# A change to a kernel

A Trainium2 kernel in Tile. Each change is traced through the code before it is run; then its result is given, and at the end why.

## The inputs

The reference program's inputs, by name, type and shape:

~~~text
L0_attn_x: float32 [8, 256, 128]
L0_attn_W_q: float32 [128, 128]
L0_attn_W_k: float32 [128, 128]
L0_attn_W_v: float32 [128, 128]
L0_ffn_Wr1: float32 [128, 64]
L0_ffn_br1: float32 [64]
L0_ffn_ln_scale: float32 [64]
L0_ffn_ln_bias: float32 [64]
L0_ffn_Wr2: float32 [64, 8]
L0_ffn_br2: float32 [8]
L0_ffn_W1: float32 [8, 128, 1024]
L0_ffn_b1: float32 [8, 1024]
L0_ffn_W2: float32 [8, 512, 128]
L0_ffn_b2: float32 [8, 128]
L1_attn_conv1_w: float32 [512, 1, 5]
L1_attn_conv1_b: float32 [512]
L1_attn_conv2_w: float32 [128, 4, 5]
L1_attn_conv2_b: float32 [128]
L1_attn_ln0_g: float32 [128]
L1_attn_ln0_b: float32 [128]
L1_attn_Wq: float32 [4, 128, 128]
L1_attn_bq: float32 [4, 128]
L1_attn_Wk: float32 [4, 128, 128]
L1_attn_bk: float32 [4, 128]
L1_attn_Wv: float32 [4, 128, 128]
L1_attn_bv: float32 [4, 128]
L1_attn_lnA_g: float32 [4, 128]
L1_attn_lnA_b: float32 [4, 128]
L1_attn_W1: float32 [128, 512]
L1_attn_b1: float32 [512]
L1_attn_W2: float32 [512, 128]
L1_attn_b2: float32 [128]
L1_attn_ln2_g: float32 [128]
L1_attn_ln2_b: float32 [128]
L1_ffn_w1_w: float32 [512, 128]
L1_ffn_w1_s: float32 [512]
L1_ffn_w2_w: float32 [512, 128]
L1_ffn_w2_s: float32 [512]
L1_ffn_h1_w: float32 [512, 512]
L1_ffn_h1_s: float32 [512]
L1_ffn_h2_w: float32 [512, 512]
L1_ffn_h2_s: float32 [512]
L1_ffn_w3_w: float32 [128, 512]
L1_ffn_w3_s: float32 [128]
~~~

## The kernel

This version passes the check below.

~~~python
from contextlib import ExitStack
import numpy as np
import concourse.bass as bass
import concourse.tile as tile
from concourse import mybir
from concourse._compat import with_exitstack
from concourse.masks import make_identity
F32 = mybir.dt.float32
I32 = mybir.dt.int32
AF = mybir.ActivationFunctionType
ALU = mybir.AluOpType
AX = mybir.AxisListType
PSUM = bass.MemoryType.PSUM
P = 128
B, N, D = 8, 256, 128
T = B * N
NB = 4
TB = T // NB
NT = TB // P
BB = TB // N
E, F = 8, 512
FC = F // P
R = 64
L, NH = 4, 16
HD = D // NH
J, KW = 4, 5
PADN = N + KW - 1
_COLS = [
    ("b1", E * 2 * FC), ("b2", E), ("conv1_w", J * KW), ("conv1_b", J), ("conv2_w", J * KW), ("conv2_b", 1),
    ("bq", L), ("fb1", FC), ("fb2", 1), ("w1_s", FC), ("w2_s", FC), ("h1_s", FC), ("h2_s", FC), ("w3_s", 1),
]
_ROWS = [
    ("br1", R), ("br2", E), ("ln0_g", D), ("ln0_b", D), ("lnA_g", L * D), ("lnA_b", L * D),
    ("bkv", L * 2 * D), ("ln2_g", D), ("ln2_b", D),
]
_TABS = [
    ("cosT", N), ("sinT", N), ("cos", N // P * D), ("ssin", N // P * D), ("rot", D), ("heads", D), ("head", NH), ("rev", E),
]
def _offsets(spec):
    at, found = 0, {}
    for name, n in spec:
        found[name] = (at, at + n)
        at += n
    return found, at
COLS, N_COLS = _offsets(_COLS)
ROWS, N_ROWS = _offsets(_ROWS)
TABS, N_TABS = _offsets(_TABS)
def _tables():
    inv = np.float32(1.0) / np.float32(10000.0) ** (np.arange(0, D, 2, dtype=np.float32) / np.float32(D))
    freqs = np.repeat(np.arange(N, dtype=np.float32)[:, None] * inv[None, :], 2, axis=-1).astype(np.float32)
    cos, sin = np.cos(freqs), np.sin(freqs)
    ssin = sin * np.where(np.arange(D) % 2 == 0, -1.0, 1.0).astype(np.float32)
    rot = np.zeros((D, D), np.float32)
    even = np.arange(0, D, 2)
    rot[even + 1, even] = -1.0
    rot[even, even + 1] = 1.0
    head = (np.arange(D)[:, None] // HD == np.arange(NH)[None, :]).astype(np.float32)
    heads = np.repeat(head, HD, axis=1) / np.float32(N)
    def by_token(a):
        return a.reshape(N // P, P, D).transpose(1, 0, 2).reshape(P, -1)
    parts = {
        "cosT": cos.T, "sinT": sin.T, "cos": by_token(cos), "ssin": by_token(ssin), "rot": rot, "heads": heads,
        "head": head, "rev": np.tile(np.arange(E, 0, -1, dtype=np.float32), (P, 1)),
    }
    tabs = np.concatenate([parts[n] for n, _ in _TABS], axis=1).astype(np.float32)
    sel = np.zeros((E, E, P), np.float32)
    sel[np.arange(E), np.arange(E), :] = 1.0
    return np.ascontiguousarray(tabs), sel
@with_exitstack
def tile_network(ctx: ExitStack, tc: tile.TileContext, a: dict, out: bass.AP):
    nc = tc.nc
    const = ctx.enter_context(tc.tile_pool(name="const", bufs=1))
    stream = ctx.enter_context(tc.tile_pool(name="stream", bufs=12))
    feat = ctx.enter_context(tc.tile_pool(name="feat", bufs=8))
    hidp = ctx.enter_context(tc.tile_pool(name="hid", bufs=3))
    tmpp = ctx.enter_context(tc.tile_pool(name="tmp", bufs=10))
    expp = ctx.enter_context(tc.tile_pool(name="experts", bufs=3))
    small = ctx.enter_context(tc.tile_pool(name="small", bufs=4))
    psp = ctx.enter_context(tc.tile_pool(name="ps", bufs=8, space=PSUM))
    def res():
        return stream.tile([P, NT, D], F32, tag="res", name="res")
    def featT():
        return feat.tile([P, TB], F32, tag="featT", name="featT")
    def hidden():
        return hidp.tile([P, J * BB * PADN], F32, tag="hid", name="hid")
    def tmp():
        return tmpp.tile([P, TB], F32, tag="tmp", name="tmp")
    def ps():
        return psp.tile([P, TB], F32, tag="ps", name="ps")
    def by_tile(ap, n=NT):
        return ap.rearrange("p (i d) -> p i d", i=n)
    def load(shape, src, tag, eng=None):
        t = const.tile(shape, F32, tag=tag, name=tag)
        (eng or nc.sync).dma_start(out=t, in_=src)
        return t
    ident = const.tile([P, P], F32, tag="ident", name="ident")
    make_identity(nc, ident)
    xs = []
    for blk in range(NB):
        x = res()
        nc.sync.dma_start(
            out=x, in_=a["x"][blk * TB : (blk + 1) * TB, :].rearrange("(i p) d -> p i d", p=P)
        )
        xs.append(x)
    wqkv = load([P, 3 * D], a["wqkv"], "wqkv", nc.gpsimd)
    wr1 = load([P, R], a["Wr1"], "wr1", nc.gpsimd)
    wr2 = load([R, E], a["Wr2"], "wr2", nc.gpsimd)
    lnr = load([R, 2], a["lnr"], "lnr", nc.gpsimd)
    cols = load([P, N_COLS], a["cols"], "cols", nc.gpsimd)
    rows = load([P, N_ROWS], a["rows"].partition_broadcast(P), "rows", nc.gpsimd)
    sel = load([E, E, P], a["sel"], "sel", nc.gpsimd)
    tabs = load([P, N_TABS], a["tabs"], "tabs", nc.gpsimd)
    experts = {}
    def load_expert(e):
        w1 = expp.tile([P, 2 * F], F32, tag="w1", name="w1")
        w2 = expp.tile([P, FC, D], F32, tag="w2", name="w2")
        nc.sync.dma_start(out=w1, in_=a["W1"][e])
        nc.sync.dma_start(out=w2, in_=a["W2"][e].rearrange("(c p) d -> p c d", p=P))
        experts[e] = (w1, w2)
    for e in range(2):
        load_expert(e)
    wq = load([P, L, D], a["Wq"].rearrange("l d c -> d l c"), "wq", nc.gpsimd)
    wkv = const.tile([P, L, 2, D], F32, tag="wkv", name="wkv")
    nc.gpsimd.dma_start(out=wkv[:, :, 0, :], in_=a["Wk"].rearrange("l d c -> d l c"))
    nc.gpsimd.dma_start(out=wkv[:, :, 1, :], in_=a["Wv"].rearrange("l d c -> d l c"))
    fw1 = load([P, F], a["fW1"], "fw1", nc.gpsimd)
    fw2 = load([P, FC, D], a["fW2"].rearrange("(c p) d -> p c d", p=P), "fw2", nc.gpsimd)
    g1 = load([P, F], a["w1T"], "g1", nc.gpsimd)
    g2 = load([P, F], a["w2T"], "g2", nc.gpsimd)
    gh1 = load([P, FC, F], a["h1T"].rearrange("(c p) o -> p c o", p=P), "gh1", nc.gpsimd)
    gh2 = load([P, FC, F], a["h2T"].rearrange("(c p) o -> p c o", p=P), "gh2", nc.gpsimd)
    g3 = load([P, FC, D], a["w3T"].rearrange("(c p) o -> p c o", p=P), "g3", nc.gpsimd)
    ones = const.tile([P, P], F32, tag="ones", name="ones")
    nc.gpsimd.memset(ones, 1.0 / N)
    def col(name, i=0):
        at = COLS[name][0] + i
        return cols[:, at : at + 1]
    def row(name, i=0, n=None):
        at, end = ROWS[name]
        n = n or end - at
        return rows[:, at + i * n : at + (i + 1) * n]
    def tab(name):
        return tabs[:, TABS[name][0] : TABS[name][1]]
    diag = const.tile([P, J * KW, P], F32, tag="diag", name="diag")
    for i in range(J * KW):
        nc.gpsimd.tensor_scalar_mul(diag[:, i, :], ident, col("conv1_w", i))
    def rsqrt(src, n, op, scalar):
        v = small.tile([P, n], F32, tag=f"rs_v{n}", name="rs_v")
        nc.vector.tensor_scalar(v, src, scalar, None, op)
        half = small.tile([P, n], I32, tag=f"rs_i{n}", name="rs_i")
        nc.vector.tensor_single_scalar(half, v.bitcast(I32), 1, ALU.logical_shift_right)
        y = small.tile([P, n], F32, tag=f"rs_y{n}", name="rs_y")
        nc.vector.tensor_scalar(y.bitcast(I32), half, -1.0, float(0x5F3759DF), ALU.mult, ALU.add)
        nc.vector.tensor_scalar(v, v, -0.5, None, ALU.mult)
        t = small.tile([P, n], F32, tag=f"rs_t{n}", name="rs_t")
        for _ in range(3):
            nc.vector.tensor_mul(t, y, v)
            nc.vector.tensor_mul(t, t, y)
            nc.vector.scalar_tensor_tensor(y, t, 1.5, y, ALU.add, ALU.mult)
        return y
    def layernorm(dst, src, eps, g=None, b=None):
        width = src.shape[-1]
        stats = small.tile([P, NT, 6], F32, tag="stats", name="stats")
        mv = small.tile([P, NT, 2], F32, tag="mv", name="mv")
        for i in range(NT):
            nc.vector.bn_stats(stats[:, i, :], src[:, i, :])
            nc.vector.bn_aggr(mv[:, i, :], stats[:, i, :])
        rstd = rsqrt(mv[:, :, 1], NT, ALU.add, eps)
        for i in range(NT):
            nc.vector.tensor_scalar(
                dst[:, i, :], src[:, i, :], mv[:, i, 0:1], rstd[:, i : i + 1], ALU.subtract, ALU.mult
            )
        if g is not None:
            shape = [P, NT, width]
            nc.vector.tensor_mul(dst, dst, g.unsqueeze(1).to_broadcast(shape))
            nc.gpsimd.tensor_add(dst, dst, b.unsqueeze(1).to_broadcast(shape))
    def transposed(src):
        p = ps()
        for i in range(NT):
            nc.tensor.transpose(p[:, i * P : (i + 1) * P], src[:, i, :], ident)
        return p
    def to_feat(src):
        p = transposed(src)
        t = featT()
        nc.scalar.copy(t, p)
        return t
    def to_tokens(srcT):
        p = ps()
        for i in range(NT):
            nc.tensor.transpose(p[:, i * P : (i + 1) * P], srcT[:, i * P : (i + 1) * P], ident)
        return by_tile(p)
    def dense(w, src, n_in=1):
        p = ps()
        for c in range(n_in):
            nc.tensor.matmul(p, lhsT=w(c), rhs=src(c), start=(c == 0), stop=(c == n_in - 1))
        return p
    def attention0(x):
        xT = to_feat(x)
        qkv = hidden()[:, : NT * 3 * D].rearrange("p (i s d) -> p i s d", i=NT, s=3)
        sums = small.tile([P, NT, 2], F32, tag="sums", name="sums")
        for i in range(NT):
            p = ps()
            nc.tensor.matmul(p[:, : 3 * D], lhsT=xT[:, i * P : (i + 1) * P], rhs=wqkv, start=True, stop=True)
            nc.scalar.copy(qkv[:, i].rearrange("p s d -> p (s d)"), p[:, : 3 * D])
        sq = hidden()[:, : NT * 2 * D].rearrange("p (i s d) -> p i s d", i=NT, s=2)
        for i in range(NT):
            nc.vector.tensor_mul(sq[:, i], qkv[:, i, 0:2, :], qkv[:, i, 0:2, :])
        nc.vector.tensor_reduce(sums, sq, AX.X, ALU.add)
        rn = rsqrt(sums.rearrange("p i s -> p (i s)"), 2 * NT, ALU.max, 1e-24)
        kv = by_tile(tmp())
        for i in range(NT):
            nc.vector.scalar_tensor_tensor(
                kv[:, i, :], qkv[:, i, 1, :], rn[:, 2 * i + 1 : 2 * i + 2], qkv[:, i, 2, :], ALU.mult, ALU.mult
            )
        feats = ps()
        tiles = NT // BB
        for b in range(BB):
            for i in range(tiles):
                nc.tensor.matmul(
                    feats[:, b * D : (b + 1) * D], lhsT=ones, rhs=kv[:, b * tiles + i, :],
                    start=(i == 0), stop=(i == tiles - 1),
                )
        s = by_tile(tmp())
        for i in range(NT):
            b = i // tiles
            nc.vector.scalar_tensor_tensor(
                s[:, i, :], qkv[:, i, 0, :], rn[:, 2 * i : 2 * i + 1], feats[:, b * D : (b + 1) * D], ALU.mult, ALU.mult
            )
        nc.vector.tensor_add(s, s, x)
        y = res()
        layernorm(y, s, 1e-5)
        return y
    xs = [attention0(x) for x in xs]
    logits = const.tile([P, NB * NT, E], F32, tag="logits", name="logits")
    xTs = [to_feat(x) for x in xs]
    def router(blk):
        p = ps()[:, : NT * R].rearrange("p (i r) -> p i r", i=NT)
        for i in range(NT):
            nc.tensor.matmul(p[:, i, :], lhsT=xTs[blk][:, i * P : (i + 1) * P], rhs=wr1, start=True, stop=True)
        h = tmp()[:, : NT * R].rearrange("p (i r) -> p i r", i=NT)
        nc.vector.tensor_add(h, p, row("br1").unsqueeze(1).to_broadcast([P, NT, R]))
        hn = tmp()[:, : NT * R].rearrange("p (i r) -> p i r", i=NT)
        layernorm(hn, h, 1e-6)
        pT = ps()
        for i in range(NT):
            nc.tensor.transpose(pT[:R, i * P : (i + 1) * P], hn[:, i, :], ident)
        hT = tmp()
        nc.scalar.activation(hT[:R, :], pT[:R, :], AF.Gelu_apprx_tanh, bias=lnr[:, 1:2], scale=lnr[:, 0:1])
        pl = ps()[:, : NT * E].rearrange("p (i e) -> p i e", i=NT)
        for i in range(NT):
            nc.tensor.matmul(pl[:, i, :], lhsT=hT[:R, i * P : (i + 1) * P], rhs=wr2, start=True, stop=True)
        nc.vector.tensor_add(
            logits[:, blk * NT : (blk + 1) * NT, :], pl, row("br2").unsqueeze(1).to_broadcast([P, NT, E])
        )
    for blk in range(NB):
        router(blk)
    NTT = NB * NT
    wide = [P, NTT, E]
    def every(name):
        return const.tile(wide, F32, tag=name, name=name)
    def each(name):
        return const.tile([P, NTT], F32, tag=name, name=name)
    def spread(v):
        return v.unsqueeze(2).to_broadcast(wide)
    probs, key, top1, top2, rest = every("probs"), every("key"), every("top1"), every("top2"), every("rest")
    m0, m1, m2, km, den = each("m0"), each("m1"), each("m2"), each("km"), each("den")
    rev = tab("rev").unsqueeze(1).to_broadcast(wide)
    nc.vector.tensor_reduce(m0, logits, AX.X, ALU.max)
    nc.vector.tensor_sub(probs, logits, spread(m0))
    nc.scalar.activation(probs, probs, AF.Exp)
    nc.vector.tensor_reduce(den, probs, AX.X, ALU.add)
    nc.vector.reciprocal(den, den)
    nc.vector.tensor_mul(probs, probs, spread(den))
    def top(dst, best, src):
        nc.vector.tensor_reduce(best, src, AX.X, ALU.max)
        nc.vector.tensor_tensor(key, src, spread(best), ALU.is_equal)
        nc.vector.tensor_mul(key, key, rev)
        nc.vector.tensor_reduce(km, key, AX.X, ALU.max)
        nc.vector.tensor_tensor(dst, key, spread(km), ALU.is_equal)
    top(top1, m1, probs)
    nc.vector.scalar_tensor_tensor(rest, top1, -2.0, probs, ALU.mult, ALU.add)
    top(top2, m2, rest)
    nc.vector.tensor_add(den, m1, m2)
    nc.vector.reciprocal(den, den)
    nc.vector.tensor_mul(m1, m1, den)
    nc.vector.tensor_mul(m2, m2, den)
    nc.vector.tensor_mul(top1, top1, spread(m1))
    nc.vector.tensor_mul(top2, top2, spread(m2))
    nc.vector.tensor_add(top1, top1, top2)
    maskT = const.tile([E, NB, TB], F32, tag="maskT", name="maskT")
    for blk in range(NB):
        p = ps()
        for i in range(NT):
            nc.tensor.transpose(p[:E, i * P : (i + 1) * P], top1[:, blk * NT + i, :], ident)
        nc.vector.tensor_copy(maskT[:, blk, :], p[:E, :])
    accs = [const.tile([P, TB], F32, tag=f"acc{blk}", name=f"acc{blk}") for blk in range(NB)]
    def expert_in(e, blk):
        w1, _ = experts[e]
        g = hidden()[:, : FC * TB].rearrange("p (c t) -> p c t", c=FC)
        for c in range(FC):
            p2 = dense(lambda _: w1[:, F + c * P : F + (c + 1) * P], lambda _: xTs[blk])
            p1 = dense(lambda _: w1[:, c * P : (c + 1) * P], lambda _: xTs[blk])
            gl = tmp()
            nc.scalar.activation(gl, p2, AF.Gelu_apprx_tanh, bias=col("b1", e * 2 * FC + FC + c))
            nc.vector.scalar_tensor_tensor(g[:, c, :], p1, col("b1", e * 2 * FC + c), gl, ALU.add, ALU.mult)
        return g
    def expert_out(e, blk, g):
        _, w2 = experts[e]
        mp = dense(lambda _: sel[:, e, :], lambda _: maskT[:, blk, :])
        m = tmp()
        nc.scalar.copy(m, mp)
        y = dense(lambda c: w2[:, c, :], lambda c: g[:, c, :], FC)
        if e == 0:
            nc.vector.scalar_tensor_tensor(accs[blk], y, col("b2", e), m, ALU.add, ALU.mult)
        else:
            ym = tmp()
            nc.vector.scalar_tensor_tensor(ym, y, col("b2", e), m, ALU.add, ALU.mult)
            nc.vector.tensor_add(accs[blk], accs[blk], ym)
    pending = None
    for e in range(E):
        if e + 2 < E:
            load_expert(e + 2)
        for blk in range(NB):
            g = expert_in(e, blk)
            if pending is not None:
                expert_out(*pending)
            pending = (e, blk, g)
    expert_out(*pending)
    def finish_experts(blk):
        s = by_tile(tmp())
        nc.vector.tensor_add(s, to_tokens(accs[blk]), xs[blk])
        y = res()
        layernorm(y, s, 1e-5)
        return y
    xs = [finish_experts(blk) for blk in range(NB)]
    def conv(x):
        xp = tmpp.tile([P, BB, PADN], F32, tag="xp", name="xp", bufs=2)
        h1 = hidden().rearrange("p (j b n) -> p j b n", j=J, b=BB)
        for t in (xp, h1):
            nc.gpsimd.memset(t[..., 0:2], 0.0)
            nc.gpsimd.memset(t[..., N + 2 : N + 4], 0.0)
        nc.scalar.copy(xp[:, :, 2 : N + 2], transposed(x).rearrange("p (b n) -> p b n", b=BB))
        for j in range(J):
            p = ps()
            for k in range(KW):
                nc.tensor.matmul(
                    p, lhsT=diag[:, j * KW + k, :], rhs=xp[:, :, k : k + N], start=(k == 0), stop=(k == KW - 1)
                )
            nc.scalar.activation(
                h1[:, j, :, 2 : N + 2], p.rearrange("p (b n) -> p b n", b=BB), AF.Gelu, bias=col("conv1_b", j)
            )
        acc = tmp()
        ab = acc.rearrange("p (b n) -> p b n", b=BB)
        for j in range(J):
            for k in range(KW):
                src, w = h1[:, j, :, k : k + N], col("conv2_w", j * KW + k)
                if j == k == 0:
                    nc.vector.tensor_scalar(ab, src, w, col("conv2_b"), ALU.mult, ALU.add)
                else:
                    nc.vector.scalar_tensor_tensor(ab, src, w, ab, ALU.mult, ALU.add)
        s = by_tile(tmp())
        nc.vector.tensor_add(s, to_tokens(acc), x)
        h = res()
        layernorm(h, s, 1e-12, row("ln0_g"), row("ln0_b"))
        return h
    hs = [conv(x) for x in xs]
    tiles = NT // BB
    per_batch = [P, BB, N]
    def linear_attention(l, h):
        hT = to_feat(h)
        q = tmp()
        nc.scalar.activation(q, dense(lambda _: wq[:, l, :], lambda _: hT), AF.Gelu, bias=col("bq", l))
        nc.gpsimd.tensor_scalar_add(q, q, 0.21)
        qr = tmp()
        qs = tmp()
        cosT = tab("cosT").unsqueeze(1).to_broadcast(per_batch)
        sinT = tab("sinT").unsqueeze(1).to_broadcast(per_batch)
        nc.gpsimd.tensor_mul(qr.rearrange("p (b n) -> p b n", b=BB), q.rearrange("p (b n) -> p b n", b=BB), cosT)
        nc.vector.tensor_mul(
            qs.rearrange("p (b n) -> p b n", b=BB),
            dense(lambda _: tab("rot"), lambda _: q).rearrange("p (b n) -> p b n", b=BB),
            sinT,
        )
        nc.vector.tensor_add(qr, qr, qs)
        kv = hidden()[:, : NT * 2 * D].rearrange("p (i s d) -> p i s d", i=NT, s=2)
        bkv = row("bkv", l, 2 * D).unsqueeze(1).to_broadcast([P, 2, 2 * D])
        for i in range(0, NT, 2):
            p = ps()
            for n in range(2):
                nc.tensor.matmul(
                    p[:, n * 2 * D : (n + 1) * 2 * D], lhsT=hT[:, (i + n) * P : (i + n + 1) * P],
                    rhs=wkv[:, l].rearrange("p s d -> p (s d)"), start=True, stop=True,
                )
            nc.vector.tensor_add(
                kv[:, i : i + 2].rearrange("p i s d -> p i (s d)"), p.rearrange("p (i c) -> p i c", i=2), bkv
            )
        k = tmp()
        nc.scalar.activation(by_tile(k), kv[:, :, 0, :], AF.Gelu)
        kr, ks = tmp(), tmp()
        kb = k.rearrange("p (b n) -> p b n", b=BB)
        cos = tab("cos").unsqueeze(1).to_broadcast(per_batch)
        nc.vector.scalar_tensor_tensor(kr.rearrange("p (b n) -> p b n", b=BB), kb, 0.21, cos, ALU.add, ALU.mult)
        pairs = k.rearrange("p (b n two) -> p b n two", b=BB, two=2)
        outs = ks.rearrange("p (b n two) -> p b n two", b=BB, two=2)
        ssin = tab("ssin").rearrange("p (n two) -> p n two", two=2)
        for side in range(2):
            nc.vector.scalar_tensor_tensor(
                outs[:, :, :, side], pairs[:, :, :, 1 - side], 0.21,
                ssin[:, :, side].unsqueeze(1).to_broadcast([P, BB, N // 2]), ALU.add, ALU.mult,
            )
        nc.gpsimd.tensor_add(kr, kr, ks)
        pm, pkv = ps(), ps()
        for b in range(BB):
            for i in range(tiles):
                t = b * tiles + i
                nc.tensor.matmul(
                    pm[:, b : b + 1], lhsT=k[:, t * P : (t + 1) * P], rhs=ones[:, 0:1],
                    start=(i == 0), stop=(i == tiles - 1),
                )
        for b in range(BB):
            for i in range(tiles):
                t = b * tiles + i
                nc.tensor.matmul(
                    pkv[:, b * D : (b + 1) * D], lhsT=kr[:, t * P : (t + 1) * P], rhs=kv[:, t, 1, :],
                    start=(i == 0), stop=(i == tiles - 1),
                )
        mean = small.tile([P, BB], F32, tag="mean", name="mean")
        nc.vector.tensor_scalar_add(mean, pm[:, :BB], 0.21)
        means = small.tile([P, BB, NH], F32, tag="means", name="means")
        for b in range(BB):
            nc.vector.tensor_scalar_mul(means[:, b, :], tab("head"), mean[:, b : b + 1])
        kvh = tmpp.tile([P, BB, D], F32, tag="kvh", name="kvh", bufs=3)
        nc.vector.tensor_mul(
            kvh, pkv[:, : BB * D].rearrange("p (b d) -> p b d", b=BB),
            tab("heads").unsqueeze(1).to_broadcast([P, BB, D]),
        )
        po, pd = ps(), ps()
        for i in range(NT):
            nc.tensor.matmul(
                pd[:, i * NH : (i + 1) * NH], lhsT=q[:, i * P : (i + 1) * P], rhs=means[:, i // tiles, :],
                start=True, stop=True,
            )
        for i in range(NT):
            nc.tensor.matmul(
                po[:, i * P : (i + 1) * P], lhsT=qr[:, i * P : (i + 1) * P], rhs=kvh[:, i // tiles, :],
                start=True, stop=True,
            )
        z = small.tile([P, NT * NH], F32, tag="z", name="z")
        nc.vector.tensor_scalar_add(z, pd[:, : NT * NH], 1e-6)
        nc.vector.reciprocal(z, z)
        s = tmp()
        nc.vector.tensor_mul(
            s.rearrange("p (h d) -> p h d", d=HD), po.rearrange("p (h d) -> p h d", d=HD),
            z.unsqueeze(2).to_broadcast([P, NT * NH, HD]),
        )
        s = by_tile(s)
        nc.vector.tensor_add(s, s, h)
        y = res()
        layernorm(y, s, 1e-12, row("lnA_g", l, D), row("lnA_b", l, D))
        return y
    for l in range(L):
        hs = [linear_attention(l, h) for h in hs]
    def ffn(h, x):
        hT = to_feat(h)
        f = hidden()[:, : FC * TB].rearrange("p (c t) -> p c t", c=FC)
        for c in range(FC):
            p = dense(lambda _: fw1[:, c * P : (c + 1) * P], lambda _: hT)
            nc.scalar.activation(f[:, c, :], p, AF.Gelu, bias=col("fb1", c))
        p = dense(lambda c: fw2[:, c, :], lambda c: f[:, c, :], FC)
        o = tmp()
        nc.scalar.activation(o, p, AF.Identity, bias=col("fb2"))
        s = by_tile(tmp())
        nc.vector.tensor_add(s, to_tokens(o), h)
        n = by_tile(tmp())
        layernorm(n, s, 1e-12, row("ln2_g"), row("ln2_b"))
        nc.vector.tensor_add(n, n, x)
        y = res()
        layernorm(y, n, 1e-5)
        return y
    xs = [ffn(h, x) for h, x in zip(hs, xs)]
    def gated(x):
        xT = to_feat(x)
        h = hidden()[:, : FC * TB].rearrange("p (c t) -> p c t", c=FC)
        for c in range(FC):
            p1 = dense(lambda _: g1[:, c * P : (c + 1) * P], lambda _: xT)
            p2 = dense(lambda _: g2[:, c * P : (c + 1) * P], lambda _: xT)
            t = tmp()
            nc.scalar.activation(t, p1, AF.Silu, scale=col("w1_s", c))
            nc.vector.scalar_tensor_tensor(h[:, c, :], p2, col("w2_s", c), t, ALU.mult, ALU.mult)
        return h
    def deeper(h, w, scale):
        o = hidden()[:, : FC * TB].rearrange("p (c t) -> p c t", c=FC)
        for c in range(FC):
            p = dense(lambda i: w[:, i, c * P : (c + 1) * P], lambda i: h[:, i, :], FC)
            nc.scalar.activation(o[:, c, :], p, AF.Gelu, scale=col(scale, c))
        return o
    for blk in range(NB):
        h = gated(xs[blk])
        h = deeper(h, gh1, "h1_s")
        h = deeper(h, gh2, "h2_s")
        o = tmp()
        nc.scalar.activation(o, dense(lambda c: g3[:, c, :], lambda c: h[:, c, :], FC), AF.Copy, scale=col("w3_s"))
        s = by_tile(tmp())
        nc.vector.tensor_add(s, to_tokens(o), xs[blk])
        y = res()
        layernorm(y, s, 1e-5)
        nc.sync.dma_start(
            out=out[blk * TB : (blk + 1) * TB, :].rearrange("(i p) d -> p i d", p=P), in_=y
        )
def _laid_out(v):
    def by_col(x):
        return x.reshape(-1, P).T
    cols = {
        "b1": by_col(v["L0_ffn_b1"]), "b2": by_col(v["L0_ffn_b2"]),
        "conv1_w": v["L1_attn_conv1_w"].reshape(P, J * KW), "conv1_b": v["L1_attn_conv1_b"].reshape(P, J),
        "conv2_w": v["L1_attn_conv2_w"].reshape(P, J * KW), "conv2_b": v["L1_attn_conv2_b"].reshape(P, 1),
        "bq": by_col(v["L1_attn_bq"]), "fb1": by_col(v["L1_attn_b1"]), "fb2": by_col(v["L1_attn_b2"]),
        "w1_s": by_col(v["L1_ffn_w1_s"]), "w2_s": by_col(v["L1_ffn_w2_s"]), "h1_s": by_col(v["L1_ffn_h1_s"]),
        "h2_s": by_col(v["L1_ffn_h2_s"]), "w3_s": by_col(v["L1_ffn_w3_s"]),
    }
    rows = {
        "br1": v["L0_ffn_br1"], "br2": v["L0_ffn_br2"], "ln0_g": v["L1_attn_ln0_g"], "ln0_b": v["L1_attn_ln0_b"],
        "lnA_g": v["L1_attn_lnA_g"], "lnA_b": v["L1_attn_lnA_b"],
        "bkv": np.concatenate([v["L1_attn_bk"], v["L1_attn_bv"]], axis=1),
        "ln2_g": v["L1_attn_ln2_g"], "ln2_b": v["L1_attn_ln2_b"],
    }
    tabs, sel = _tables()
    return {
        "x": v["L0_attn_x"].reshape(T, D),
        "wqkv": np.concatenate([v["L0_attn_W_q"].T, v["L0_attn_W_k"].T, v["L0_attn_W_v"].T], axis=1),
        "Wr1": v["L0_ffn_Wr1"], "Wr2": v["L0_ffn_Wr2"],
        "lnr": np.stack([v["L0_ffn_ln_scale"], v["L0_ffn_ln_bias"]], axis=1),
        "cols": np.concatenate([cols[n] for n, _ in _COLS], axis=1),
        "rows": np.concatenate([rows[n].reshape(-1) for n, _ in _ROWS]),
        "sel": sel, "tabs": tabs,
        "W1": v["L0_ffn_W1"], "W2": v["L0_ffn_W2"],
        "Wq": v["L1_attn_Wq"], "Wk": v["L1_attn_Wk"], "Wv": v["L1_attn_Wv"],
        "fW1": v["L1_attn_W1"], "fW2": v["L1_attn_W2"],
        "w1T": v["L1_ffn_w1_w"].T, "w2T": v["L1_ffn_w2_w"].T, "h1T": v["L1_ffn_h1_w"].T,
        "h2T": v["L1_ffn_h2_w"].T, "w3T": v["L1_ffn_w3_w"].T,
    }
def kernel(**inputs):
    import concourse.bacc as _bacc
    from concourse.bass_utils import run_bass_kernel_spmd as _run
    nc = _bacc.Bacc("TRN2", target_bir_lowering=False, num_devices=1)
    arrays, aps = {}, {}
    for name, x in _laid_out({n: np.asarray(x) for n, x in inputs.items()}).items():
        x = np.ascontiguousarray(x)
        arrays[f"in_{name}_dram"] = x
        aps[name] = nc.dram_tensor(f"in_{name}_dram", x.shape, mybir.dt.from_np(x.dtype), kind="ExternalInput").ap()
    out = nc.dram_tensor("out_0_dram", (T, D), F32, kind="ExternalOutput").ap()
    with tile.TileContext(nc) as tc:
        tile_network(tc, aps, out)
    r = _run(nc, [arrays], core_ids=[0])
    return r.results[0]["out_0_dram"].reshape(B, N, D)
~~~

## The check

Each version is built for the chip and then run in the instruction-level simulator with its race detector on. The run must end, and the outputs must be finite and agree with the reference within bounds. A version can fail by a data race, a semaphore race, a deadlock, NaN or inf, wrong values, a read of memory that it has not written, or a refusal by the build. The simulator fills memory that was never written with NaN and refuses most reads of bytes that still belong to an earlier tile. Tile gives a tile its slot at its first write; tiles of one tag take their slots in the order in which the code first writes them, while other ready work may be reordered; a deadlock over slots is found when the kernel is built.

## Change 1, to the kernel above

~~~diff
--- before.py
+++ after.py
@@ -72,11 +72,13 @@
     const = ctx.enter_context(tc.tile_pool(name="const", bufs=1))
     stream = ctx.enter_context(tc.tile_pool(name="stream", bufs=12))
     feat = ctx.enter_context(tc.tile_pool(name="feat", bufs=8))
-    hidp = ctx.enter_context(tc.tile_pool(name="hid", bufs=3))
-    tmpp = ctx.enter_context(tc.tile_pool(name="tmp", bufs=10))
-    expp = ctx.enter_context(tc.tile_pool(name="experts", bufs=3))
-    small = ctx.enter_context(tc.tile_pool(name="small", bufs=4))
+    hidp = ctx.enter_context(tc.tile_pool(name="hid", bufs=4))
+    small = ctx.enter_context(tc.tile_pool(name="small", bufs=6))
     psp = ctx.enter_context(tc.tile_pool(name="ps", bufs=8, space=PSUM))
+    first = ctx.enter_context(ExitStack())
+    once = first.enter_context(tc.tile_pool(name="once", bufs=1))
+    expp = first.enter_context(tc.tile_pool(name="experts", bufs=2))
+    tmpp = first.enter_context(tc.tile_pool(name="tmp", bufs=10))
     def res():
         return stream.tile([P, NT, D], F32, tag="res", name="res")
     def featT():
@@ -89,10 +91,21 @@
         return psp.tile([P, TB], F32, tag="ps", name="ps")
     def by_tile(ap, n=NT):
         return ap.rearrange("p (i d) -> p i d", i=n)
-    def load(shape, src, tag, eng=None):
-        t = const.tile(shape, F32, tag=tag, name=tag)
-        (eng or nc.sync).dma_start(out=t, in_=src)
+    def load(shape, src, tag, pool=const):
+        t = pool.tile(shape, F32, tag=tag, name=tag)
+        nc.gpsimd.dma_start(out=t, in_=src)
         return t
+    def interleaved(chains):
+        chains = list(chains)
+        results, going = [None] * len(chains), list(range(len(chains)))
+        while going:
+            for i in list(going):
+                try:
+                    next(chains[i])
+                except StopIteration as end:
+                    results[i] = end.value
+                    going.remove(i)
+        return results
     ident = const.tile([P, P], F32, tag="ident", name="ident")
     make_identity(nc, ident)
     xs = []
@@ -102,14 +115,14 @@
             out=x, in_=a["x"][blk * TB : (blk + 1) * TB, :].rearrange("(i p) d -> p i d", p=P)
         )
         xs.append(x)
-    wqkv = load([P, 3 * D], a["wqkv"], "wqkv", nc.gpsimd)
-    wr1 = load([P, R], a["Wr1"], "wr1", nc.gpsimd)
-    wr2 = load([R, E], a["Wr2"], "wr2", nc.gpsimd)
-    lnr = load([R, 2], a["lnr"], "lnr", nc.gpsimd)
-    cols = load([P, N_COLS], a["cols"], "cols", nc.gpsimd)
-    rows = load([P, N_ROWS], a["rows"].partition_broadcast(P), "rows", nc.gpsimd)
-    sel = load([E, E, P], a["sel"], "sel", nc.gpsimd)
-    tabs = load([P, N_TABS], a["tabs"], "tabs", nc.gpsimd)
+    wqkv = load([P, 3 * D], a["wqkv"], "wqkv", once)
+    wr1 = load([P, R], a["Wr1"], "wr1", once)
+    wr2 = load([R, E], a["Wr2"], "wr2", once)
+    lnr = load([R, 2], a["lnr"], "lnr", once)
+    cols = load([P, N_COLS], a["cols"], "cols")
+    rows = load([P, N_ROWS], a["rows"].partition_broadcast(P), "rows")
+    sel = load([E, E, P], a["sel"], "sel", once)
+    tabs = load([P, N_TABS], a["tabs"], "tabs")
     experts = {}
     def load_expert(e):
         w1 = expp.tile([P, 2 * F], F32, tag="w1", name="w1")
@@ -119,17 +132,17 @@
         experts[e] = (w1, w2)
     for e in range(2):
         load_expert(e)
-    wq = load([P, L, D], a["Wq"].rearrange("l d c -> d l c"), "wq", nc.gpsimd)
+    wq = load([P, L, D], a["Wq"].rearrange("l d c -> d l c"), "wq")
     wkv = const.tile([P, L, 2, D], F32, tag="wkv", name="wkv")
     nc.gpsimd.dma_start(out=wkv[:, :, 0, :], in_=a["Wk"].rearrange("l d c -> d l c"))
     nc.gpsimd.dma_start(out=wkv[:, :, 1, :], in_=a["Wv"].rearrange("l d c -> d l c"))
-    fw1 = load([P, F], a["fW1"], "fw1", nc.gpsimd)
-    fw2 = load([P, FC, D], a["fW2"].rearrange("(c p) d -> p c d", p=P), "fw2", nc.gpsimd)
-    g1 = load([P, F], a["w1T"], "g1", nc.gpsimd)
-    g2 = load([P, F], a["w2T"], "g2", nc.gpsimd)
-    gh1 = load([P, FC, F], a["h1T"].rearrange("(c p) o -> p c o", p=P), "gh1", nc.gpsimd)
-    gh2 = load([P, FC, F], a["h2T"].rearrange("(c p) o -> p c o", p=P), "gh2", nc.gpsimd)
-    g3 = load([P, FC, D], a["w3T"].rearrange("(c p) o -> p c o", p=P), "g3", nc.gpsimd)
+    fw1 = load([P, F], a["fW1"], "fw1")
+    fw2 = load([P, FC, D], a["fW2"].rearrange("(c p) d -> p c d", p=P), "fw2")
+    g1 = load([P, F], a["w1T"], "g1")
+    g2 = load([P, F], a["w2T"], "g2")
+    gh1 = load([P, FC, F], a["h1T"].rearrange("(c p) o -> p c o", p=P), "gh1")
+    gh2 = load([P, FC, F], a["h2T"].rearrange("(c p) o -> p c o", p=P), "gh2")
+    g3 = load([P, FC, D], a["w3T"].rearrange("(c p) o -> p c o", p=P), "g3")
     ones = const.tile([P, P], F32, tag="ones", name="ones")
     nc.gpsimd.memset(ones, 1.0 / N)
     def col(name, i=0):
@@ -196,17 +209,20 @@
         return p
     def attention0(x):
         xT = to_feat(x)
+        yield
         qkv = hidden()[:, : NT * 3 * D].rearrange("p (i s d) -> p i s d", i=NT, s=3)
         sums = small.tile([P, NT, 2], F32, tag="sums", name="sums")
         for i in range(NT):
             p = ps()
             nc.tensor.matmul(p[:, : 3 * D], lhsT=xT[:, i * P : (i + 1) * P], rhs=wqkv, start=True, stop=True)
             nc.scalar.copy(qkv[:, i].rearrange("p s d -> p (s d)"), p[:, : 3 * D])
-        sq = hidden()[:, : NT * 2 * D].rearrange("p (i s d) -> p i s d", i=NT, s=2)
+        yield
+        sq = once.tile([P, NT, 2, D], F32, tag="sq", name="sq", bufs=2)
         for i in range(NT):
             nc.vector.tensor_mul(sq[:, i], qkv[:, i, 0:2, :], qkv[:, i, 0:2, :])
         nc.vector.tensor_reduce(sums, sq, AX.X, ALU.add)
         rn = rsqrt(sums.rearrange("p i s -> p (i s)"), 2 * NT, ALU.max, 1e-24)
+        yield
         kv = by_tile(tmp())
         for i in range(NT):
             nc.vector.scalar_tensor_tensor(
@@ -220,6 +236,7 @@
                     feats[:, b * D : (b + 1) * D], lhsT=ones, rhs=kv[:, b * tiles + i, :],
                     start=(i == 0), stop=(i == tiles - 1),
                 )
+        yield
         s = by_tile(tmp())
         for i in range(NT):
             b = i // tiles
@@ -230,8 +247,8 @@
         y = res()
         layernorm(y, s, 1e-5)
         return y
-    xs = [attention0(x) for x in xs]
-    logits = const.tile([P, NB * NT, E], F32, tag="logits", name="logits")
+    xs = interleaved(attention0(x) for x in xs)
+    logits = once.tile([P, NB * NT, E], F32, tag="logits", name="logits")
     xTs = [to_feat(x) for x in xs]
     def router(blk):
         p = ps()[:, : NT * R].rearrange("p (i r) -> p i r", i=NT)
@@ -239,27 +256,29 @@
             nc.tensor.matmul(p[:, i, :], lhsT=xTs[blk][:, i * P : (i + 1) * P], rhs=wr1, start=True, stop=True)
         h = tmp()[:, : NT * R].rearrange("p (i r) -> p i r", i=NT)
         nc.vector.tensor_add(h, p, row("br1").unsqueeze(1).to_broadcast([P, NT, R]))
+        yield
         hn = tmp()[:, : NT * R].rearrange("p (i r) -> p i r", i=NT)
         layernorm(hn, h, 1e-6)
+        yield
         pT = ps()
         for i in range(NT):
             nc.tensor.transpose(pT[:R, i * P : (i + 1) * P], hn[:, i, :], ident)
         hT = tmp()
         nc.scalar.activation(hT[:R, :], pT[:R, :], AF.Gelu_apprx_tanh, bias=lnr[:, 1:2], scale=lnr[:, 0:1])
+        yield
         pl = ps()[:, : NT * E].rearrange("p (i e) -> p i e", i=NT)
         for i in range(NT):
             nc.tensor.matmul(pl[:, i, :], lhsT=hT[:R, i * P : (i + 1) * P], rhs=wr2, start=True, stop=True)
         nc.vector.tensor_add(
             logits[:, blk * NT : (blk + 1) * NT, :], pl, row("br2").unsqueeze(1).to_broadcast([P, NT, E])
         )
-    for blk in range(NB):
-        router(blk)
+    interleaved(router(blk) for blk in range(NB))
     NTT = NB * NT
     wide = [P, NTT, E]
     def every(name):
-        return const.tile(wide, F32, tag=name, name=name)
+        return once.tile(wide, F32, tag=name, name=name)
     def each(name):
-        return const.tile([P, NTT], F32, tag=name, name=name)
+        return once.tile([P, NTT], F32, tag=name, name=name)
     def spread(v):
         return v.unsqueeze(2).to_broadcast(wide)
     probs, key, top1, top2, rest = every("probs"), every("key"), every("top1"), every("top2"), every("rest")
@@ -287,13 +306,7 @@
     nc.vector.tensor_mul(top1, top1, spread(m1))
     nc.vector.tensor_mul(top2, top2, spread(m2))
     nc.vector.tensor_add(top1, top1, top2)
-    maskT = const.tile([E, NB, TB], F32, tag="maskT", name="maskT")
-    for blk in range(NB):
-        p = ps()
-        for i in range(NT):
-            nc.tensor.transpose(p[:E, i * P : (i + 1) * P], top1[:, blk * NT + i, :], ident)
-        nc.vector.tensor_copy(maskT[:, blk, :], p[:E, :])
-    accs = [const.tile([P, TB], F32, tag=f"acc{blk}", name=f"acc{blk}") for blk in range(NB)]
+    accs = [once.tile([P, TB], F32, tag=f"acc{blk}", name=f"acc{blk}") for blk in range(NB)]
     def expert_in(e, blk):
         w1, _ = experts[e]
         g = hidden()[:, : FC * TB].rearrange("p (c t) -> p c t", c=FC)
@@ -316,23 +329,35 @@
             ym = tmp()
             nc.vector.scalar_tensor_tensor(ym, y, col("b2", e), m, ALU.add, ALU.mult)
             nc.vector.tensor_add(accs[blk], accs[blk], ym)
-    pending = None
+    maskT = once.tile([E, NB, TB], F32, tag="maskT", name="maskT")
+    def transpose_mask(blk):
+        p = ps()
+        for i in range(NT):
+            nc.tensor.transpose(p[:E, i * P : (i + 1) * P], top1[:, blk * NT + i, :], ident)
+        nc.vector.tensor_copy(maskT[:, blk, :], p[:E, :])
+    pending = []
     for e in range(E):
-        if e + 2 < E:
-            load_expert(e + 2)
+        if e > 0 and e + 1 < E:
+            load_expert(e + 1)
         for blk in range(NB):
-            g = expert_in(e, blk)
-            if pending is not None:
-                expert_out(*pending)
-            pending = (e, blk, g)
-    expert_out(*pending)
+            pending.append((e, blk, expert_in(e, blk)))
+            if len(pending) > 2:
+                done = pending.pop(0)
+                if done[0] == 0:
+                    transpose_mask(done[1])
+                expert_out(*done)
+    for step in pending:
+        expert_out(*step)
     def finish_experts(blk):
         s = by_tile(tmp())
         nc.vector.tensor_add(s, to_tokens(accs[blk]), xs[blk])
+        yield
         y = res()
         layernorm(y, s, 1e-5)
         return y
-    xs = [finish_experts(blk) for blk in range(NB)]
+    xs = interleaved(finish_experts(blk) for blk in range(NB))
+    first.close()
+    tmpp = ctx.enter_context(tc.tile_pool(name="tmp1", bufs=28))
     def conv(x):
         xp = tmpp.tile([P, BB, PADN], F32, tag="xp", name="xp", bufs=2)
         h1 = hidden().rearrange("p (j b n) -> p j b n", j=J, b=BB)
@@ -349,6 +374,7 @@
             nc.scalar.activation(
                 h1[:, j, :, 2 : N + 2], p.rearrange("p (b n) -> p b n", b=BB), AF.Gelu, bias=col("conv1_b", j)
             )
+            yield
         acc = tmp()
         ab = acc.rearrange("p (b n) -> p b n", b=BB)
         for j in range(J):
@@ -358,30 +384,21 @@
                     nc.vector.tensor_scalar(ab, src, w, col("conv2_b"), ALU.mult, ALU.add)
                 else:
                     nc.vector.scalar_tensor_tensor(ab, src, w, ab, ALU.mult, ALU.add)
+            yield
         s = by_tile(tmp())
         nc.vector.tensor_add(s, to_tokens(acc), x)
         h = res()
         layernorm(h, s, 1e-12, row("ln0_g"), row("ln0_b"))
         return h
-    hs = [conv(x) for x in xs]
+    hs = interleaved(conv(x) for x in xs)
     tiles = NT // BB
     per_batch = [P, BB, N]
     def linear_attention(l, h):
         hT = to_feat(h)
+        yield
         q = tmp()
         nc.scalar.activation(q, dense(lambda _: wq[:, l, :], lambda _: hT), AF.Gelu, bias=col("bq", l))
         nc.gpsimd.tensor_scalar_add(q, q, 0.21)
-        qr = tmp()
-        qs = tmp()
-        cosT = tab("cosT").unsqueeze(1).to_broadcast(per_batch)
-        sinT = tab("sinT").unsqueeze(1).to_broadcast(per_batch)
-        nc.gpsimd.tensor_mul(qr.rearrange("p (b n) -> p b n", b=BB), q.rearrange("p (b n) -> p b n", b=BB), cosT)
-        nc.vector.tensor_mul(
-            qs.rearrange("p (b n) -> p b n", b=BB),
-            dense(lambda _: tab("rot"), lambda _: q).rearrange("p (b n) -> p b n", b=BB),
-            sinT,
-        )
-        nc.vector.tensor_add(qr, qr, qs)
         kv = hidden()[:, : NT * 2 * D].rearrange("p (i s d) -> p i s d", i=NT, s=2)
         bkv = row("bkv", l, 2 * D).unsqueeze(1).to_broadcast([P, 2, 2 * D])
         for i in range(0, NT, 2):
@@ -394,6 +411,18 @@
             nc.vector.tensor_add(
                 kv[:, i : i + 2].rearrange("p i s d -> p i (s d)"), p.rearrange("p (i c) -> p i c", i=2), bkv
             )
+        yield
+        qr, qs = tmp(), tmp()
+        cosT = tab("cosT").unsqueeze(1).to_broadcast(per_batch)
+        sinT = tab("sinT").unsqueeze(1).to_broadcast(per_batch)
+        nc.gpsimd.tensor_mul(qr.rearrange("p (b n) -> p b n", b=BB), q.rearrange("p (b n) -> p b n", b=BB), cosT)
+        nc.vector.tensor_mul(
+            qs.rearrange("p (b n) -> p b n", b=BB),
+            dense(lambda _: tab("rot"), lambda _: q).rearrange("p (b n) -> p b n", b=BB),
+            sinT,
+        )
+        nc.vector.tensor_add(qr, qr, qs)
+        yield
         k = tmp()
         nc.scalar.activation(by_tile(k), kv[:, :, 0, :], AF.Gelu)
         kr, ks = tmp(), tmp()
@@ -409,6 +438,7 @@
                 ssin[:, :, side].unsqueeze(1).to_broadcast([P, BB, N // 2]), ALU.add, ALU.mult,
             )
         nc.gpsimd.tensor_add(kr, kr, ks)
+        yield
         pm, pkv = ps(), ps()
         for b in range(BB):
             for i in range(tiles):
@@ -434,6 +464,7 @@
             kvh, pkv[:, : BB * D].rearrange("p (b d) -> p b d", b=BB),
             tab("heads").unsqueeze(1).to_broadcast([P, BB, D]),
         )
+        yield
         po, pd = ps(), ps()
         for i in range(NT):
             nc.tensor.matmul(
@@ -445,6 +476,7 @@
                 po[:, i * P : (i + 1) * P], lhsT=qr[:, i * P : (i + 1) * P], rhs=kvh[:, i // tiles, :],
                 start=True, stop=True,
             )
+        yield
         z = small.tile([P, NT * NH], F32, tag="z", name="z")
         nc.vector.tensor_scalar_add(z, pd[:, : NT * NH], 1e-6)
         nc.vector.reciprocal(z, z)
@@ -455,29 +487,33 @@
         )
         s = by_tile(s)
         nc.vector.tensor_add(s, s, h)
+        yield
         y = res()
         layernorm(y, s, 1e-12, row("lnA_g", l, D), row("lnA_b", l, D))
         return y
     for l in range(L):
-        hs = [linear_attention(l, h) for h in hs]
+        hs = interleaved(linear_attention(l, h) for h in hs)
     def ffn(h, x):
         hT = to_feat(h)
         f = hidden()[:, : FC * TB].rearrange("p (c t) -> p c t", c=FC)
         for c in range(FC):
             p = dense(lambda _: fw1[:, c * P : (c + 1) * P], lambda _: hT)
             nc.scalar.activation(f[:, c, :], p, AF.Gelu, bias=col("fb1", c))
+        yield
         p = dense(lambda c: fw2[:, c, :], lambda c: f[:, c, :], FC)
         o = tmp()
         nc.scalar.activation(o, p, AF.Identity, bias=col("fb2"))
         s = by_tile(tmp())
         nc.vector.tensor_add(s, to_tokens(o), h)
+        yield
         n = by_tile(tmp())
         layernorm(n, s, 1e-12, row("ln2_g"), row("ln2_b"))
         nc.vector.tensor_add(n, n, x)
+        yield
         y = res()
         layernorm(y, n, 1e-5)
         return y
-    xs = [ffn(h, x) for h, x in zip(hs, xs)]
+    xs = interleaved(ffn(h, x) for h, x in zip(hs, xs))
     def gated(x):
         xT = to_feat(x)
         h = hidden()[:, : FC * TB].rearrange("p (c t) -> p c t", c=FC)
~~~

### Trace

1. The diff, hunk by hunk.
 - Pools: `hid` 3 to 4, `small` 4 to 6, `experts` 3 to 2. `once`, `experts` and `tmp` (10) move under `first`.
 - `load` takes a pool and always uses gpsimd. New `interleaved` steps generators round robin.
 - `wqkv`, `wr1`, `wr2`, `lnr` and `sel` move to `once`.
 - `attention0` gains four yields; `sq` moves from `hid` to `once`, bufs=2.
 - `router` gains three yields. `logits`, the top-2 tiles, `accs` and `maskT` move to `once`.
 - The expert loop runs two steps behind, `load_expert(e + 1)` starts at e=1, and `transpose_mask` is done per block.
 - `finish_experts` yields; `first.close()` follows; `tmpp` is rebound to `tmp1` with 28 slots.
 - `conv` yields inside its first j loop and its second; its four calls are interleaved.
 - `linear_attention` yields seven times and its q-rotation moves below kv. `ffn` yields three times.

2. Space in bytes per partition.
 - `const`: ident 512, cols 576, rows 10528, tabs 5216, wq 2048, wkv 4096, fw1, fw2, g1 and g2 8192, gh1 and gh2 16384, g3 2048, ones 512, diag 10240; 60352.
 - Stream 24576, feat 16384, hid 4 × 8320 = 33280, small about 4992. The persistent total is 139584.
 - First phase: `once` about 33920, experts 12288, tmp 20480, so 206272.
 - Second phase: 28 × 2048 + 2 × 2080 + 3 × 1024 = 64576, so 204160.
 - The Trainium skill's SBUF page gives about 208 KiB usable (212992). Both phases fit, by more than 5 KiB.

3. Names. Does `tmp()` use the closed pool after `first.close()`? It reads `tmpp` from the enclosing function when called, and that name is rebound to `tmp1`. After the close, no line reads `once` or `experts` tiles: `cols`, `rows`, `tabs`, `wq`, `diag` and `ones` stay in `const`. This closes.

4. `attention0` with four chains.
 - `hidden()` is held once per chain, four of four slots. `sq` has two slots; does chain 2 block? Chain 0's `sq` is last read by `tensor_reduce` in the same stage, before chain 2's first write, so it frees.
 - `rn` holds four of six `rs_y8` slots. `feats` holds four of eight `ps` slots across a yield. The stream holds at most 4 `x` and 4 `y` of 12.
 - `sums` is written and read by its own chain, four of six slots. No cycle here.

5. `router`. After stage 1 four `h` are live; stage 2 adds `hn`, at most eight of ten `tmp` slots before `h` frees. `hT` follows with four `hn` live. All four `logits` slices are written before `tensor_reduce(m0, ...)`.

6. Experts.
 - At e=1, `load_expert(2)` needs the slots of expert 0 while `pending` holds (0,2) and (0,3). Does the DMA block those readers? `expert_out(0,2)` needs `w2` of expert 0, `g` and `maskT`; `expert_in(1,0)` needs `w1` of expert 1. Neither depends on the new load, so expert 0 is finished and the DMA follows.
 - Middle trip e=4: `load_expert(5)` reuses expert 3's slots, with (3,2) and (3,3) pending; the same reasoning applies. At e=7 nothing is loaded.
 - `hid`: two pending plus one new, three of four slots.
 - `maskT`: pops of e=0 steps are (0,0) and (0,1) during e=0, then (0,2) and (0,3) during e=1; each runs `transpose_mask` before `expert_out`. The two left at the end are (7,2) and (7,3), so every slice is written first.

7. `conv`, interleaved four ways. The line `xp = tmpp.tile([P, BB, PADN], F32, tag="xp", name="xp", bufs=2)` is unchanged: two slots, four chains. How long does an `xp` live? The matmuls read `rhs=xp[:, :, k : k + N]` for j = 0 to 3 (J is 4), with a `yield` after each j. So `xp0` is read until chain 0's fourth round.
 Round 1 in code order:
 - Chain 0: `xp0` takes slot 0; `h1` takes hid slot 0; a `ps` tile for the transpose; a `ps` tile for j=0.
 - Chain 1: `xp1` takes slot 1, with the same pattern.
 - Chain 2: `nc.gpsimd.memset(t[..., 0:2], 0.0)` is the first write of `xp2`. It needs `xp0` released, which needs chain 0's j=3 matmuls.

8. Can other work reach chain 0's j=3 while `xp2` waits? Chain 0's j=1 starts with `p = ps()` and its first matmul. By the stated rule, tiles of one tag are first written in code order.
 - The `ps` order is: chain 0 transpose, chain 0 j=0, chain 1 transpose, chain 1 j=0, chain 2 transpose, chain 2 j=0, chain 3 transpose, chain 3 j=0, chain 0 j=1.
 - Chain 2's j=0 matmul reads `xp2`, so that `ps` tile cannot be first written before `xp2` is filled.
 - So chain 0's j=1 tile cannot be written, nor its j=2 and j=3.
 - The cycle: `xp2` waits for `xp0`'s release; the release waits for chain 0's j=3 matmuls; their `ps` tiles come after chain 2's j=0 tile; that tile waits for `xp2`.
 Eight `ps` slots do not help, since the order binds and not the count. Reordering of ready work does not help either, because nothing in the cycle is ready.

9. The remaining places.
 - `kvh` has bufs=3 with four chains. `kvh3` needs chain 0's `po` matmuls; `po0` and `pd0` come after `pm3` and `pkv3` in the `ps` order, but those two are written without `kvh3`. They proceed, so this closes.
 - `tmp1`: seven tiles per chain (q, qr, qs, k, kr, ks, s) times four is 28.
 - Stream in attention layers and `ffn`: 4 `xs`, 4 `h`, 4 `y`, at most 12.
 - `po` and `pd` across the yield: eight of eight `ps` slots; the readers that follow need no new `ps` tile.

10. Weighing. The first phase closes, space included. The `xp` cycle follows from the code order on every schedule, and slot deadlocks are found at the build, ahead of any numerical result. The forecast is a deadlock over the two `xp` slots in `conv`.

Verdict before the run: it deadlocks (chance of passing: 4 in 100).

### Result

The version deadlocked.

~~~text
DeadlockException: Deadlock detected!
Tile xp_2357 (needed by I-2359, InstMemset from kernel.py::365) is waiting for a slot of tag 'xp' (without tag= or offset=, a tile's tag is its name) of pool 'tmp1' (bufs=2); all of that tag's slots are held by xp_2319, xp_2338.
If the tiles on a line above must be live at the same time, raise bufs= for their tag or give some of them another tag.
  line 588, in kernel: with tile.TileContext(nc) as tc:
~~~

## Trying a fix

Steps 7 and 8 found this cycle: `xp_2357`, whose memset is I-2359, is chain 2's padded input, and `xp_2319` and `xp_2338` of chains 0 and 1 hold both slots of `bufs=2`. Interleaving `conv` set it off; three slots would only move it to chain 3, so four are needed.

~~~diff
--- before.py
+++ after.py
@@ -360,5 +360,5 @@
     tmpp = ctx.enter_context(tc.tile_pool(name="tmp1", bufs=28))
     def conv(x):
-        xp = tmpp.tile([P, BB, PADN], F32, tag="xp", name="xp", bufs=2)
+        xp = tmpp.tile([P, BB, PADN], F32, tag="xp", name="xp", bufs=4)
         h1 = hidden().rearrange("p (j b n) -> p j b n", j=J, b=BB)
         for t in (xp, h1):
~~~

Four `xp` slots serve four chains, so no memset waits for another chain's last convolution and every `ps` tile can be written in order. Two more tiles of 2080 bytes raise the second phase from 204160 to 208320, under 212992. What could still show is a hidden deadlock: `kvh` has three slots, but `po0` and `pd0` need nothing of the fourth, so it closes; `hid` is exactly full. Chance of passing: 88 in 100.

The patched version passed the check.

The run confirms the cause and that three `kvh` slots suffice for four chains; the patched version was not run on a chip. The patch cures the fault for the check and adds no order: all of change 1 stays. It gives up 4160 bytes per partition, and the second phase holds 208320. The check passed with no other place mended.

## Why change 1 failed

The deciding rule, stated with the check, is that tiles of one tag are first written in the order in which the code writes them; it puts the `ps` tiles of chain 0's later trips behind that of a chain still waiting for an `xp`. Before the change, `hs = [conv(x) for x in xs]` wrote all of one call's matmuls before the next call's memset, so two slots were enough.

On a chip. The build stops while the instructions are being ordered, so no program exists and nothing reaches a chip.

The trace in hindsight. Steps 7 and 8 decided the case, and they hold: two `xp` slots, four chains, a lifetime to j=3, and the `ps` order that closes the cycle. The space totals of step 2 recount to 206272 and 204160 bytes.

Step 9's finding that `kvh` with three slots closes was open while the build stopped at `xp`. The patched version kept `bufs=3` there and passed, which bears it out. The pass supports the other closings too, such as the `load_expert` order and the 28 `tmp1` slots.

To carry over. When calls that ran one after another are turned into interleaved generators, compare each tag's `bufs` with the number of its tiles that all chains together keep live across a `yield`; where the slots are fewer, check whether the code order of another tag, here `ps`, keeps the releasing reads behind the waiting write.
